# A change to a kernel

A Trainium2 kernel in Tile for eight cores. Each change is traced through the code before it is run; then its result is given, and at the end why.

## The inputs

From the reference program:

~~~python
kernel_name = 'mk_metaformer_d1_conv_nchw384_0df0a3'
~~~

The reference program's inputs, by name, type and shape, before any split over the cores:

~~~text
x: bfloat16 [8, 384, 32, 32]
L0_conv_qkv_w: bfloat16 [384, 1152]
L0_conv_qkv_b: bfloat16 [1152]
L0_conv_proj_w: bfloat16 [384, 384]
L0_conv_proj_b: bfloat16 [384]
L0_conv_mlp_w1: bfloat16 [2, 192]
L0_conv_mlp_b1: bfloat16 [192]
L0_conv_mlp_w2: bfloat16 [192, 8]
L0_conv_mlp_b2: bfloat16 [8]
L0_ffn_W1: bfloat16 [1536, 384]
L0_ffn_b1: bfloat16 [1536]
L0_ffn_W2: bfloat16 [384, 1536]
L0_ffn_b2: bfloat16 [384]
~~~

## The kernel

This version passes the check below.

~~~python
from contextlib import ExitStack
import ml_dtypes
import numpy as np
import concourse.bass as bass
from concourse import mybir
from concourse.libnrt import PhysicalAddress, get_dma_mask_from_physical, logical_to_physical_core_id
F = mybir.dt.float32
B = mybir.dt.bfloat16
ACT = mybir.ActivationFunctionType
ALU = mybir.AluOpType
AX = mybir.AxisListType
ET = mybir.EngineType
LIM = 127.99999
SC = 48.0 ** -0.5
def input_shard_spec():
    return {"x": (("core_a", "core_b", "hbm"), None, None, None)}
def fl(ap):
    return ap.rearrange("p a b -> p (a b)")
def _consts():
    u, cc = np.meshgrid(31.0 - np.arange(63), 31.0 - np.arange(64), indexing="ij")
    rel = np.stack([u.reshape(-1), cc.reshape(-1), np.full(4032, 31.0)]).astype(ml_dtypes.bfloat16)
    return rel
def kernel(tc, ins, outs):
    nc = tc.nc
    x = ins["x"]
    qkv_w, qkv_b = ins["L0_conv_qkv_w"], ins["L0_conv_qkv_b"]
    proj_w, proj_b = ins["L0_conv_proj_w"], ins["L0_conv_proj_b"]
    mw1, mb1, mw2 = ins["L0_conv_mlp_w1"], ins["L0_conv_mlp_b1"], ins["L0_conv_mlp_w2"]
    W1, b1, W2, b2 = ins["L0_ffn_W1"], ins["L0_ffn_b1"], ins["L0_ffn_W2"], ins["L0_ffn_b2"]
    egrid = nc.dram_tensor("egrid", [8, 4032], B)
    pidm = nc.inline_tensor(np.array([[1.0]] * 5 + [[0.0]] * 3, dtype=np.float32), "ffnmask")
    reld = nc.inline_tensor(_consts(), "reltab")
    idd = nc.inline_tensor(np.eye(128, dtype=np.float32), "ident")
    idbd = nc.inline_tensor(np.eye(128).astype(ml_dtypes.bfloat16), "identb")
    pid = nc.sync.partition_id()
    with tc.sbuf_pool(name="c", bufs=1) as c, tc.sbuf_pool(name="w", bufs=2) as w, \
            tc.psum_pool(name="s", bufs=3) as psS, tc.psum_pool(name="pv", bufs=1) as psV, \
            tc.psum_pool(name="mi", bufs=1) as psM, ExitStack() as st:
        early = st.enter_context(ExitStack())
        ep = early.enter_context(tc.sbuf_pool(name="early", bufs=1))
        ms = st.enter_context(tc.manual_schedule(
            engines={ET.PE, ET.Activation, ET.DVE, ET.Pool, ET.SP}))
        rel = ep.tile([3, 4032], B, name="rel")
        nc.scalar.dma_start(out=rel[:], in_=reld[:, :])
        w1s = c.tile([3, 192], B, name="w1s")
        nc.scalar.dma_start(out=w1s[0:2], in_=mw1[:, :])
        nc.scalar.dma_start(out=w1s[2:3], in_=mb1[:].unsqueeze(0))
        nc.scalar.preload_act_table_set("gelu_and_others")
        xt = c.tile([128, 3, 1024], B, name="xt")
        xv = x[0].rearrange("(k p) h w -> p k (h w)", p=128)
        for n in range(2):
            nc.sync.dma_start(out=xt[:, :, n * 512:(n + 1) * 512], in_=xv[:, :, n * 512:(n + 1) * 512])
        idb = c.tile([128, 128], B, name="idb")
        nc.sync.dma_start(out=idb[:], in_=idbd[:, :])
        w2b = c.tile([128, 3, 8], B, name="w2b")
        nc.vector.memset(w2b[:], 0.0)
        wraw = c.tile([128, 3, 1152], B, name="wraw")
        nc.sync.dma_start(out=wraw[:], in_=qkv_w[:, :].rearrange("(k p) n -> p k n", p=128))
        nc.sync.dma_start(out=w2b[:, 0], in_=mw2[0:128, :])
        nc.sync.dma_start(out=w2b[0:64, 1], in_=mw2[128:192, :])
        nc.sync.dma_start(out=w2b[64:128, 2], in_=mw2[128:192, :])
        bqb = c.tile([128, 8], B, name="bqb")
        nc.vector.memset(bqb[:], 0.0)
        for hh in range(2):
            nc.sync.dma_start(
                out=bqb[hh * 64:hh * 64 + 48, 0:4],
                in_=qkv_b[0:384].rearrange("(j e d) -> e d j", e=2, d=48)[hh])
        idf = c.tile([128, 128], F, name="idf")
        nc.sync.dma_start(out=idf[:], in_=idd[:, :])
        w1t = c.tile([128, 3, 1536], B, name="w1t")
        nc.sync.dma_start_transpose(out=w1t[:], in_=W1[:, :])
        w2t = c.tile([128, 12, 384], B, name="w2t")
        nc.sync.dma_start_transpose(out=w2t[:], in_=W2[:, :])
        for hh in range(2):
            nc.sync.dma_start(
                out=bqb[hh * 64:hh * 64 + 48, 4:8],
                in_=qkv_b[768:1152].rearrange("(j e d) -> e d j", e=2, d=48)[hh])
        small = c.tile([128, 18], B, name="small")
        nc.sync.dma_start(out=small[:, 0:3], in_=proj_b[:].rearrange("(k p) -> p k", p=128))
        nc.sync.dma_start(out=small[:, 3:6], in_=b2[:].rearrange("(k p) -> p k", p=128))
        nc.sync.dma_start(out=small[:, 6:18], in_=b1[:].rearrange("(k p) -> p k", p=128))
        msk = c.tile([128, 1], F, name="msk")
        nc.sync.dma_start(out=msk[:], in_=pidm[bass.ds(pid, 1), :].broadcast_to([128, 1]))
        ones = c.tile([128, 128], B, name="ones")
        nc.vector.memset(ones[:], 1.0)
        onesf = c.tile([1, 128], F, name="onesf")
        nc.vector.memset(onesf[:], 1.0)
        mhalf = c.tile([128, 4], F, name="mhalf")
        nc.vector.memset(mhalf[:], -0.5)
        w2f = c.tile([128, 3, 32], F, name="w2f")
        nc.vector.memset(w2f[:], 0.0)
        qT = [c.tile([128, 1024], B, name=f"qT{j}") for j in range(4)]
        kT = [c.tile([128, 1024], B, name=f"kT{j}") for j in range(4)]
        vs = [c.tile([128, 8, 2, 64], B, name=f"vs{j}") for j in range(4)]
        wqk = [c.tile([128, 3, 2, 2, 64], B, name=f"wqk{j}") for j in range(4)]
        for j in range(4):
            nc.vector.memset(wqk[j][:, :, :, :, 48:64], 0.0)
            nc.vector.memset(vs[j][:, :, :, 48:64], 1.0)
        wp = c.tile([128, 4, 384], B, name="wp")
        nc.gpsimd.memset(wp[:], 0.0)
        xn = c.tile([128, 3, 1024], B, name="xn", tag="xn")
        hidA = ep.tile([128, 4, 1008], F, name="hidA")
        hidB = ep.tile([128, 2, 1008], F, name="hidB")
        def relmm(i):
            ps = psS.tile([128, 2, 512], F, name="ps", tag="s")
            for m in range(2):
                if i < 4:
                    nc.tensor.matmul(ps[:, m, 0:504], lhsT=w1s[:, 0:128],
                                     rhs=rel[:, i * 1008 + m * 504:i * 1008 + m * 504 + 504], start=True, stop=True)
                else:
                    for e in range(2):
                        o = (2 * e + i - 4) * 1008 + m * 504
                        nc.tensor.matmul(ps[64 * e:64 * e + 64, m, 0:504], lhsT=w1s[:, 128:192],
                                         rhs=rel[:, o:o + 504], start=True, stop=True, skip_group_check=True)
            dst = hidA[:, i] if i < 4 else hidB[:, i - 4]
            nc.scalar.activation(dst.rearrange("p (m f) -> p m f", m=2), ps[:, :, 0:504], ACT.Gelu, scale=1.0 / 31.0)
        gp = []
        def gridmm(kc):
            if not gp:
                gp.append(psV.tile([128, 512], F, name="gp0", tag="pv"))
                gp.append(psM.tile([128, 512], F, name="gp1", tag="mi"))
            for m in range(2):
                for q in range(4):
                    hid = hidA[:, q] if kc == 0 else hidB[:, q % 2]
                    nc.tensor.matmul(gp[m][32 * q:32 * q + 32, 0:504], lhsT=w2f[:, 0 if kc == 0 else 1 + q // 2],
                                     rhs=hid[:, m * 504:m * 504 + 504],
                                     start=(kc == 0), stop=(kc == 1), skip_group_check=True)
        def ln_sq(src, n):
            sq = w.tile([128, 3, 512], B, name="sq", tag="sq")
            sl = slice(n * 512, (n + 1) * 512)
            nc.vector.tensor_tensor(sq[:], src[:, :, sl], src[:, :, sl], op=ALU.mult)
            return sq
        def ln_sum(src, n, sq, pool, tag):
            ps = pool.tile([128, 512], F, name="lns", tag=tag)
            for i in range(4):
                for k in range(3):
                    o = n * 512 + i * 128
                    nc.tensor.matmul(ps[:, i:i + 1], lhsT=src[:, k, o:o + 128], rhs=ones[:, 0:1],
                                     start=(k == 0), stop=(k == 2), skip_group_check=True)
            for i in range(4):
                for k in range(3):
                    nc.tensor.matmul(ps[:, 4 + i:5 + i], lhsT=sq[:, k, i * 128:(i + 1) * 128], rhs=ones[:, 0:1],
                                     start=(k == 0), stop=(k == 2), skip_group_check=True)
            return ps
        def ln_small(ps, eps):
            s8 = w.tile([128, 8], F, name="s8", tag="s8")
            nc.vector.tensor_scalar(s8[:], ps[:, 0:8], 1.0 / 384.0, None, op0=ALU.mult)
            hl = w.tile([128, 12], B, name="hl", tag="hl")
            nc.vector.tensor_copy(hl[:, 0:4], s8[:, 0:4])
            nc.vector.tensor_tensor(hl[:, 4:8], s8[:, 0:4], hl[:, 0:4], op=ALU.subtract)
            m2 = w.tile([128, 4], F, name="m2", tag="m2")
            nc.vector.tensor_tensor(m2[:], s8[:, 0:4], s8[:, 0:4], op=ALU.mult)
            var = w.tile([128, 4], F, name="var", tag="var")
            nc.vector.tensor_tensor(var[:], s8[:, 4:8], m2[:], op=ALU.subtract)
            nc.vector.tensor_scalar(var[:], var[:], 0.0, eps, op0=ALU.max, op1=ALU.add)
            nc.gpsimd.tensor_tensor(hl[:, 8:12], var[:], mhalf[:], op=ALU.pow)
            return hl
        def bcol(ap):
            return ap.broadcast_to([128, 128])
        def ln_bm(hl, mb):
            for i in range(4):
                o = mb[:, i * 128:(i + 1) * 128]
                nc.tensor.matmul(o, lhsT=bcol(hl[:, i:i + 1]), rhs=idb[:], start=True, stop=False, skip_group_check=True)
                nc.tensor.matmul(o, lhsT=bcol(hl[:, 4 + i:5 + i]), rhs=idb[:], start=False, stop=True, skip_group_check=True)
        def ln_br(hl, rb):
            for i in range(4):
                nc.tensor.matmul(rb[:, i * 128:(i + 1) * 128], lhsT=bcol(hl[:, 8 + i:9 + i]), rhs=idb[:],
                                 start=True, stop=True, skip_group_check=True)
        def ln_d(src, n, mb):
            d = w.tile([128, 3, 512], B, name="d", tag="d")
            nc.vector.tensor_tensor(d[:], src[:, :, n * 512:(n + 1) * 512], mb.unsqueeze(1).broadcast_to([128, 3, 512]),
                                    op=ALU.subtract)
            return d
        def ln_r(rb, act):
            rs = w.tile([128, 512], B, name="rs", tag="rs")
            if act:
                nc.scalar.activation(rs[:], rb, ACT.Copy)
            else:
                nc.vector.tensor_copy(rs[:], rb)
            return rs
        def ln_m(dst, n, d, rs):
            nc.vector.tensor_tensor(dst[:, :, n * 512:(n + 1) * 512], d[:], rs[:].unsqueeze(1).broadcast_to([128, 3, 512]),
                                    op=ALU.mult)
        def wpad(j):
            for t in range(2):
                nc.gpsimd.tensor_copy(wqk[j][:, :, t, :, 0:48],
                                      wraw[:, :, t * 384 + j * 96:t * 384 + j * 96 + 96].rearrange("p k (e d) -> p k e d", e=2))
        def rev(n):
            hi = 1023 - n * 512
            lo = hi - 512
            return slice(hi, lo if lo >= 0 else None, -1)
        def qk_mm(j, t, n, ps):
            for k in range(3):
                nc.tensor.matmul(ps, lhsT=fl(wqk[j][:, k, t]), rhs=xn[:, k, n * 512:(n + 1) * 512],
                                 start=(k == 0), stop=(k == 2))
        warm = c.tile([128, 512], B, name="warm")
        nc.vector.memset(warm[:], 1.0)
        wps = psM.tile([128, 512], F, name="wps", tag="mi")
        for i in range(6):
            nc.tensor.matmul(wps[:], lhsT=ones[:], rhs=warm[:], start=True, stop=True)
        bqf = c.tile([128, 4], F, name="bqf")
        relmm(0)
        relmm(1)
        relmm(2)
        sq0 = ln_sq(xt, 0)
        st0 = ln_sum(xt, 0, sq0, psM, "mi")
        sq1 = ln_sq(xt, 1)
        hl0 = ln_small(st0, 1e-6)
        relmm(3)
        st1 = ln_sum(xt, 1, sq1, psV, "pv")
        relmm(4)
        relmm(5)
        mb0 = psS.tile([128, 2, 512], F, name="mb0", tag="s")
        ln_bm(hl0, mb0[:, 0])
        d0 = ln_d(xt, 0, mb0[:, 0])
        ln_br(hl0, mb0[:, 1])
        rs0 = ln_r(mb0[:, 1], False)
        ln_m(xn, 0, d0, rs0)
        wpad(0)
        hl1 = ln_small(st1, 1e-6)
        nc.vector.tensor_copy(bqf[:], bqb[:, 0:4])
        nc.scalar.preload_act_table_set("natural_log_exp_and_others")
        kq0 = psS.tile([128, 2, 512], F, name="kq0", tag="s")
        qk_mm(0, 1, 0, kq0[:, 0])
        nc.scalar.activation(kT[0][:, 0:512], kq0[:, 0], ACT.Copy)
        qk_mm(0, 0, 0, kq0[:, 1])
        nc.scalar.activation(qT[0][:, rev(0)], kq0[:, 1], ACT.Identity, bias=bqf[:, 0:1])
        nc.vector.tensor_copy(w2f[:, :, 0:8], w2b[:])
        mb1 = psS.tile([128, 2, 512], F, name="mb1", tag="s")
        ln_bm(hl1, mb1[:, 0])
        d1 = ln_d(xt, 1, mb1[:, 0])
        ln_br(hl1, mb1[:, 1])
        rs1 = ln_r(mb1[:, 1], False)
        ln_m(xn, 1, d1, rs1)
        gridmm(0)
        gridmm(1)
        for j in range(1, 4):
            wpad(j)
        smf = c.tile([128, 18], F, name="smf")
        pbf, b2f, b1f = smf[:, 0:3], smf[:, 3:6], smf[:, 6:18]
        for hh in range(2):
            nc.sync.dma_start(
                out=wp[hh * 64:hh * 64 + 48],
                in_=proj_w[:, :].rearrange("(j e d) n -> e d j n", e=2, d=48)[hh])
        gm = c.tile([128, 2], F, name="gm")
        for m in range(2):
            nc.vector.tensor_reduce(gm[:, m:m + 1], gp[m][:, 0:504], AX.X, ALU.max)
        nc.vector.tensor_tensor(gm[:, 0:1], gm[:, 0:1], gm[:, 1:2], op=ALU.max)
        early.close()
        att = st.enter_context(ExitStack())
        ptp = att.enter_context(tc.sbuf_pool(name="pt", bufs=20, reuse_waits="tile"))
        ea = att.enter_context(tc.sbuf_pool(name="ea", bufs=1, reuse_waits="tile"))
        E = [ea.tile([128, 2, 60, 32], B, name=f"E{j}") for j in range(4)]
        gr = c.tile([1, 32], F, name="gr")
        gr4 = c.tile([1, 4, 32], F, name="gr4")
        nbias = c.tile([128, 1], F, name="nbias")
        eg = c.tile([128, 2, 504], B, name="eg")
        def gmax():
            tp = psS.tile([128, 2, 512], F, name="tp", tag="s")
            nc.tensor.transpose(tp[0:1, 0, 0:128], gm[:, 0:1], idf[:])
            nc.vector.tensor_reduce(gr[:], tp[0:1, 0, 0:128].rearrange("p (q h) -> p h q", q=4), AX.X, ALU.max)
            nc.vector.tensor_copy(gr4[:], gr[:].unsqueeze(1).broadcast_to([1, 4, 32]))
            nc.tensor.matmul(tp[:, 1, 0:1], lhsT=fl(gr4[:]), rhs=onesf[0:1, 0:1], start=True, stop=True)
            nc.vector.tensor_scalar(nbias[:], tp[:, 1, 0:1], -1.0, 66.0, op0=ALU.mult, op1=ALU.add)
        def egrid_exp():
            for m in range(2):
                nc.scalar.activation(eg[:, m], gp[m][:, 0:504], ACT.Exp, bias=nbias[:, 0:1])
            for q in range(4):
                nc.sync.dma_start(out=egrid[:, q * 1008:(q + 1) * 1008], in_=fl(eg[32 * q:32 * q + 8]))
            for h in range(8):
                for a in range(4):
                    nc.sync.dma_start(out=E[h // 2][32 * a:32 * a + 32, h % 2],
                                      in_=bass.AP(tensor=egrid, offset=h * 4032 + a * 64, ap=[[1, 32], [64, 60], [1, 32]]))
        def kq1():
            ps = psS.tile([128, 2, 512], F, name="kq1", tag="s")
            qk_mm(0, 1, 1, ps[:, 0])
            nc.vector.tensor_copy(kT[0][:, 512:1024], ps[:, 0])
            qk_mm(0, 0, 1, ps[:, 1])
            nc.vector.tensor_scalar(qT[0][:, rev(1)], ps[:, 1], bqf[:, 0:1], None, op0=ALU.add)
        def q_proj(j, n):
            ps = psM.tile([128, 512], F, name="psq", tag="mi")
            qk_mm(j, 0, n, ps[:])
            nc.vector.tensor_scalar(qT[j][:, rev(n)], ps[:], bqf[:, j:j + 1], None, op0=ALU.add)
        def k_proj(j, n):
            ps = psM.tile([128, 512], F, name="psk", tag="mi")
            qk_mm(j, 1, n, ps[:])
            nc.vector.tensor_copy(kT[j][:, n * 512:(n + 1) * 512], ps[:])
        def v_proj(j, n):
            ps = psM.tile([128, 512], F, name="psv", tag="mi")
            for i in range(4):
                kt = 4 * n + i
                for k in range(3):
                    nc.tensor.matmul(ps[:, i * 96:(i + 1) * 96], lhsT=xn[:, k, kt * 128:(kt + 1) * 128],
                                     rhs=wraw[:, k, 768 + j * 96:864 + j * 96], start=(k == 0), stop=(k == 2),
                                     skip_group_check=True)
            nc.vector.tensor_copy(vs[j][:, 4 * n:4 * n + 4, :, 0:48],
                                  ps[:, 0:384].rearrange("p (t e d) -> p t e d", t=4, e=2))
        oT = [c.tile([128, 1024], B, name=f"oT{j}") for j in range(4)]
        ous = {}
        def norm_a(j, n, pv):
            ou = w.tile([128, 512], B, name="ou", tag="ou")
            nc.vector.tensor_copy(ou[:], pv[:])
            ous[j, n] = ou
        def norm_b(j, n):
            ou = ous[j, n]
            lp = psM.tile([128, 512], F, name="lp", tag="mi")
            for q in range(4):
                nc.tensor.matmul(lp[:, 2 * q:2 * q + 2], lhsT=ou[:, q * 128:(q + 1) * 128], rhs=sel[:],
                                 start=True, stop=True, skip_group_check=True)
            lr = w.tile([128, 8], F, name="lr", tag="lr")
            nc.vector.reciprocal(lr[:], lp[:, 0:8])
            lb = w.tile([128, 8], B, name="lb", tag="lb")
            nc.vector.tensor_copy(lb[:], lr[:])
            ous[j, n] = (ou, lb)
        def norm_c(j, n):
            ou, lb = ous.pop((j, n))
            rb = psM.tile([128, 512], F, name="rb", tag="mi")
            for q in range(4):
                for hh in range(2):
                    nc.tensor.matmul(rb[64 * hh:64 * hh + 64, q * 128:(q + 1) * 128],
                                     lhsT=lb[:, 2 * q + hh:2 * q + hh + 1].broadcast_to([128, 64]), rhs=idb[:],
                                     start=True, stop=True, skip_group_check=True)
            nc.vector.tensor_tensor(oT[j][:, rev(1 - n)], rb[:], ou[:], op=ALU.mult)
        nm1 = c.tile([128, 5], F, name="nm1")
        nm2 = c.tile([128, 5], F, name="nm2")
        def bin_mean1(g):
            ps = psM.tile([128, 512], F, name="psb", tag="mi")
            for k in range(3):
                nc.tensor.matmul(ps[:, 0:307], lhsT=ones[:], rhs=w1t[:, k, g * 307:(g + 1) * 307], start=(k == 0), stop=(k == 2))
            nc.vector.tensor_reduce(nm1[:, g:g + 1], ps[:, 0:307], AX.X, ALU.add)
        def bin_mean2():
            ps = psM.tile([128, 512], F, name="psb", tag="mi")
            for k in range(12):
                nc.tensor.matmul(ps[:, 0:380], lhsT=ones[:], rhs=w2t[:, k, 0:380], start=(k == 0), stop=(k == 11))
            nc.vector.tensor_reduce(nm2[:, 0:5], ps[:, 0:380].rearrange("p (g f) -> p g f", g=5), AX.X, ALU.add)
        def bin_scale(nm, cnt):
            nc.vector.tensor_scalar(nm[:], nm[:], 1.0 / cnt, None, op0=ALU.mult)
        def bin_apply(wt, g, gs, nm):
            v = wt[:, :, g * gs:(g + 1) * gs]
            nc.vector.tensor_scalar(v, v, nm[:, g:g + 1], 1e30, op0=ALU.subtract, op1=ALU.mult)
            nc.vector.tensor_scalar(v, v, 1.0, -1.0, op0=ALU.min, op1=ALU.max)
        def vbias():
            ps = psM.tile([128, 512], F, name="psvb", tag="mi")
            for m in range(3):
                for j in range(4):
                    nc.tensor.matmul(ps[:, m:m + 1], lhsT=wp[:, j, m * 128:(m + 1) * 128], rhs=bqb[:, 4 + j:5 + j],
                                     start=(j == 0), stop=(j == 3), skip_group_check=True)
            nc.vector.tensor_copy(smf[:], small[:])
            nc.vector.tensor_tensor(pbf, pbf, ps[:, 0:3], op=ALU.add)
        t = c.tile([128, 3, 1024], B, name="t")
        tn = c.tile([128, 3, 1024], B, name="tn", tag="xn")
        def proj(n, m):
            ps = psM.tile([128, 512], F, name="psp", tag="mi")
            sl = slice(n * 512, (n + 1) * 512)
            for j in range(4):
                nc.tensor.matmul(ps[:], lhsT=wp[:, j, m * 128:(m + 1) * 128], rhs=oT[j][:, sl],
                                 start=(j == 0), stop=(j == 3))
            nc.vector.scalar_tensor_tensor(t[:, m, sl], in0=ps[:], scalar=pbf[:, m:m + 1], in1=xt[:, m, sl],
                                           op0=ALU.add, op1=ALU.add)
        l2 = {}
        def ln2_a(n):
            sq = ln_sq(t, n)
            st_ = ln_sum(t, n, sq, psM, "mi")
            l2[n] = ln_small(st_, 1e-5)
        def ln2_b(n):
            mb = psM.tile([128, 512], F, name="mb2", tag="mi")
            ln_bm(l2[n], mb[:])
            d = ln_d(t, n, mb[:])
            rb = psV.tile([128, 512], F, name="rb2", tag="pv")
            ln_br(l2[n], rb[:])
            rs = ln_r(rb[:], True)
            ln_m(tn, n, d, rs)
        units = [(j, n, kt) for j in range(4) for n in range(2) for kt in range(8)]
        N = len(units)
        C = N // 2
        fill = {}
        def at(step, f, *a):
            fill.setdefault(step, []).append((f, a))
        at(0, kq1)
        at(0, egrid_exp)
        at(1, v_proj, 0, 0)
        at(2, v_proj, 0, 1)
        for j in range(1, 4):
            b0 = 8 * (j - 1)
            for i, (f, n) in enumerate(((q_proj, 0), (k_proj, 0), (k_proj, 1), (v_proj, 0), (v_proj, 1), (q_proj, 1))):
                at(b0 + (2 if j == 1 else 1) + i, f, j, n)
        for g in range(5):
            at(4 + g, bin_mean1, g)
        at(9, bin_scale, nm1, 307.0 * 384.0)
        at(9, bin_mean2)
        at(10, bin_scale, nm2, 76.0 * 1536.0)
        at(11, vbias)
        for g in range(5):
            at(12 + 2 * g, bin_apply, w1t, g, 307, nm1)
            at(13 + 2 * g, bin_apply, w2t, g, 76, nm2)
        stile, ptile, pvt = {}, {}, {}
        def qk(i):
            j, n, kt = units[i]
            s = psS.tile([128, 2, 512], F, name="s", tag="s")
            qo = 512 * (1 - n)
            for hh in range(2):
                r = slice(64 * hh, 64 * hh + 64)
                nc.tensor.matmul(s[:, hh], lhsT=kT[j][r, kt * 128:(kt + 1) * 128], rhs=qT[j][r, qo:qo + 512],
                                 start=True, stop=True)
            stile[i] = s
        def soft(i):
            p = ptp.tile([128, 2, 512], B, name="p")
            nc.scalar.activation(p[:], stile.pop(i)[:], ACT.Exp, scale=SC)
            ptile[i] = p
        def mult(i):
            j, n, kt = units[i]
            p = ptile[i]
            ro = 4 * kt + 16 * (1 - n)
            ew = E[j][:, :, ro:ro + 16].rearrange("p e a b -> p e (a b)")
            (nc.gpsimd if i % 4 == 1 else nc.vector).tensor_tensor(p[:], p[:], ew, op=ALU.mult)
        def pvm(i):
            j, n, kt = units[i]
            if kt == 0:
                pvt[j, n] = psV.tile([128, 512], F, name="pv", tag="pv")
            pv = pvt[j, n]
            p = ptile.pop(i)
            for hh in range(2):
                nc.tensor.matmul(pv[64 * hh:64 * hh + 64, :], lhsT=vs[j][:, kt, hh], rhs=p[:, hh],
                                 start=(kt == 0), stop=(kt == 7), skip_group_check=True)
        LAG0 = 6
        qk(0)
        qk(1)
        gmax()
        nc.vector.memset(w1t[:, :, 1535:1536], 0.0)
        nc.vector.memset(w2t[:, :, 380:384], 0.0)
        sel = c.tile([128, 2], B, name="sel")
        nc.vector.tensor_copy(sel[:, 0:1], idf[:, 48:49])
        nc.vector.tensor_copy(sel[:, 1:2], idf[:, 112:113])
        emitted = 0
        cy = 0
        while cy < C or emitted < N or fill:
            if cy < C:
                soft(2 * cy)
                soft(2 * cy + 1)
            fs = fill.pop(cy, [])
            if cy == 0:
                for f, a in fs:
                    f(*a)
                fs = []
            if cy + 1 < C:
                qk(2 * cy + 2)
                qk(2 * cy + 3)
            if cy % 2 == 1 and cy >= LAG0 - 1 and emitted < N:
                nb = 2 if emitted + 8 <= 2 * cy - 2 else 1
                if cy >= C:
                    nb = 1
                for _ in range(nb):
                    for i in range(emitted, emitted + 4):
                        pvm(i)
                    emitted += 4
                    j, n, kt = units[emitted - 1]
                    if kt == 7:
                        norm_a(j, n, pvt.pop((j, n)))
                        at(cy + 1, norm_b, j, n)
                        at(cy + 2, norm_c, j, n)
                        if j == 3:
                            for m in range(3):
                                at(cy + 3, proj, n, m)
                            at(cy + 4, ln2_a, n)
                            at(cy + 5, ln2_b, n)
            for f, a in fs:
                f(*a)
            if cy < C:
                mult(2 * cy)
                mult(2 * cy + 1)
            cy += 1
        att.close()
        lt = st.enter_context(tc.sbuf_pool(name="late", bufs=1, reuse_waits="tile"))
        def gscale(mx, mult, tag):
            mx1 = c.tile([128, 1], F, name="mx1" + tag)
            nc.vector.tensor_reduce(mx1[:], mx[:], AX.X, ALU.max)
            tp = psM.tile([128, 512], F, name="tpg", tag="mi")
            nc.tensor.transpose(tp[0:1, 0:128], mx1[:], idf[:])
            g = c.tile([1, 4], F, name="g" + tag)
            nc.vector.tensor_reduce(g[:, 0:1], tp[0:1, 0:128], AX.X, ALU.max)
            nc.vector.tensor_scalar(g[:, 1:2], g[:, 0:1], 1e-5, 1.0 / 128.0, op0=ALU.add, op1=ALU.mult)
            nc.vector.reciprocal(g[:, 2:3], g[:, 1:2])
            gb = psM.tile([128, 512], F, name="gb", tag="mi")
            nc.tensor.matmul(gb[:, 0:1], lhsT=onesf[0:1, :], rhs=g[:, 2:3], start=True, stop=True)
            s = c.tile([128, 1], F, name="s" + tag)
            if mult is None:
                nc.vector.tensor_copy(s[:], gb[:, 0:1])
            else:
                nc.vector.tensor_tensor(s[:], gb[:, 0:1], mult[:], op=ALU.mult)
            return s
        y = lt.tile([128, 12, 1024], B, name="y")
        mx = c.tile([128, 24], F, name="mx")
        for n in range(2):
            sl = slice(n * 512, (n + 1) * 512)
            for m in range(12):
                pool, tag = ((psS, "s"), (psS, "s"), (psS, "s"), (psV, "pv"), (psM, "mi"))[m % 5]
                ps = pool.tile([128, 512], F, name="psf", tag=tag)
                for k in range(3):
                    nc.tensor.matmul(ps[:], lhsT=w1t[:, k, m * 128:(m + 1) * 128], rhs=tn[:, k, sl],
                                     start=(k == 0), stop=(k == 2))
                nc.scalar.activation(y[:, m, sl], ps[:], ACT.Identity, bias=b1f[:, m:m + 1])
                nc.vector.tensor_reduce(mx[:, 12 * n + m:12 * n + m + 1], y[:, m, sl], AX.X, ALU.max, apply_absolute_value=True)
        s1 = gscale(mx, None, "1")
        acc = [psS.tile([128, 2, 512], F, name=f"acc{o}", tag="s") for o in range(3)]
        def accs(o, n):
            return acc[o][:, n]
        for m in range(12):
            nc.scalar.activation(y[:, m], y[:, m], ACT.Gelu, scale=s1[:, 0:1])
            nc.vector.tensor_scalar(y[:, m], y[:, m], LIM, None, op0=ALU.min)
            for o in range(3):
                for n in range(2):
                    nc.tensor.matmul(accs(o, n), lhsT=w2t[:, m, o * 128:(o + 1) * 128], rhs=y[:, m, n * 512:(n + 1) * 512],
                                     start=(m == 0), stop=(m == 11))
        z = lt.tile([128, 3, 1024], F, name="z")
        mz = c.tile([128, 6], F, name="mz")
        for o in range(3):
            for n in range(2):
                sl = slice(n * 512, (n + 1) * 512)
                nc.scalar.activation(z[:, o, sl], accs(o, n), ACT.Identity, bias=b2f[:, o:o + 1])
                nc.vector.tensor_reduce(mz[:, 2 * o + n:2 * o + n + 1], z[:, o, sl], AX.X, ALU.max, apply_absolute_value=True)
        s2 = gscale(mz, msk, "2")
        ob = [c.tile([128, 1024], B, name=f"ob{o}") for o in range(3)]
        for o in range(3):
            nc.vector.tensor_scalar(z[:, o], z[:, o], s2[:, 0:1], LIM, op0=ALU.mult, op1=ALU.min)
            nc.vector.scalar_tensor_tensor(ob[o][:], in0=z[:, o], scalar=-LIM, in1=t[:, o], op0=ALU.max, op1=ALU.add)
        ev = [lt.tile([128, 8, 1024], B, name=f"ev{o}") for o in range(3)]
        with tc.collective(replica_groups=[list(range(8))], shared_outs=[e[:] for e in ev], sems=3) as cc:
            for arm in tc.SwitchCoreId([ET.Pool], n=512):
                r = arm.logical % 8
                dst = logical_to_physical_core_id(arm.logical - r, arm.node_id_4, trn_type="TRN2")
                pa = PhysicalAddress.from_phys(dst)
                mask = get_dma_mask_from_physical(arm.pa.phys, dst)
                total = 0
                for q in range(8):
                    pq = logical_to_physical_core_id(arm.logical - r + q, arm.node_id_4, trn_type="TRN2")
                    total += bin(get_dma_mask_from_physical(pq, dst)).count("1")
                for o in range(3):
                    cc.remote_dma(ev[o][:, r], ob[o][:], remote_sem=cc.sems[o], pid=pa.pnc, routing_id=pa.rid,
                                  dma_engine_mask=mask)
                if r == 0:
                    for o in range(3):
                        cc.wait_inc(cc.sems[o], total, acquire=[ev[o][:]])
        for k in tc.Switch({ET.SP: pid}, 8):
            if k == 0:
                for o in range(3):
                    for r in range(0, 8, 4):
                        nc.sync.dma_start(out=outs[0][r:r + 4, o * 128:(o + 1) * 128].rearrange("r p h w -> p r (h w)"),
                                          in_=ev[o][:, r:r + 4])
~~~

## The check

Each version is built for the chip and then run in the instruction-level simulator with its race detector on. The run must end, and the outputs must be finite and agree with the reference within bounds. A version can fail by a data race, a semaphore race, a deadlock, NaN or inf, wrong values, a read of memory that it has not written, or a refusal by the build. The simulator fills memory that was never written with NaN and refuses most reads of bytes that still belong to an earlier tile. Tile gives a tile its slot at its first write; tiles of one tag take their slots in the order in which the code first writes them, while other ready work may be reordered; a deadlock over slots is found when the kernel is built. The race detector takes semaphore waits and drains, with what follows from them, as order. Queue order serves between TensorE's matmuls and transposes, except in the row-tile case below; on another engine it does not order a compute instruction's write after an earlier compute instruction's read, whatever the distance. It also counts as data races, when nothing orders them, two engines on one PSUM bank and 32-partition quadrant, reads included; two matmuls from different row tiles of one tiling mode into one bank and quadrant; and two Pool instructions in which different Q7 cores both read or both write the same 16 partitions, the cores being counted from each operand's start partition. A wait on an engine's compute instruction covers its earlier compute instructions. Most reads of SBUF or PSUM bytes last written under another tensor's name are refused, padding included.

## Change 1, to the kernel above

~~~diff
--- before.py
+++ after.py
@@ -40,9 +40,15 @@
         ep = early.enter_context(tc.sbuf_pool(name="early", bufs=1))
         ms = st.enter_context(tc.manual_schedule(
             engines={ET.PE, ET.Activation, ET.DVE, ET.Pool, ET.SP}))
-        rel = ep.tile([3, 4032], B, name="rel")
-        nc.scalar.dma_start(out=rel[:], in_=reld[:, :])
-        w1s = c.tile([3, 192], B, name="w1s")
+        ones = c.tile([128, 128], B, name="ones")
+        nc.vector.memset(ones[:], 1.0)
+        warm = c.tile([128, 512], B, name="warm")
+        nc.vector.memset(warm[:], 1.0)
+        rel = ep.tile([128, 4032], B, name="rel")
+        w1s = c.tile([128, 192], B, name="w1s")
+        relg = rel[:].rearrange("(g p) f -> g p f", g=4)
+        for g in range(4):
+            nc.sync.dma_start(out=relg[g, 0:3], in_=reld[:, :])
         nc.scalar.dma_start(out=w1s[0:2], in_=mw1[:, :])
         nc.scalar.dma_start(out=w1s[2:3], in_=mb1[:].unsqueeze(0))
         nc.scalar.preload_act_table_set("gelu_and_others")
@@ -81,8 +87,6 @@
         nc.sync.dma_start(out=small[:, 6:18], in_=b1[:].rearrange("(k p) -> p k", p=128))
         msk = c.tile([128, 1], F, name="msk")
         nc.sync.dma_start(out=msk[:], in_=pidm[bass.ds(pid, 1), :].broadcast_to([128, 1]))
-        ones = c.tile([128, 128], B, name="ones")
-        nc.vector.memset(ones[:], 1.0)
         onesf = c.tile([1, 128], F, name="onesf")
         nc.vector.memset(onesf[:], 1.0)
         mhalf = c.tile([128, 4], F, name="mhalf")
@@ -101,19 +105,32 @@
         xn = c.tile([128, 3, 1024], B, name="xn", tag="xn")
         hidA = ep.tile([128, 4, 1008], F, name="hidA")
         hidB = ep.tile([128, 2, 1008], F, name="hidB")
-        def relmm(i):
-            ps = psS.tile([128, 2, 512], F, name="ps", tag="s")
-            for m in range(2):
-                if i < 4:
-                    nc.tensor.matmul(ps[:, m, 0:504], lhsT=w1s[:, 0:128],
-                                     rhs=rel[:, i * 1008 + m * 504:i * 1008 + m * 504 + 504], start=True, stop=True)
-                else:
-                    for e in range(2):
-                        o = (2 * e + i - 4) * 1008 + m * 504
-                        nc.tensor.matmul(ps[64 * e:64 * e + 64, m, 0:504], lhsT=w1s[:, 128:192],
-                                         rhs=rel[:, o:o + 504], start=True, stop=True, skip_group_check=True)
-            dst = hidA[:, i] if i < 4 else hidB[:, i - 4]
-            nc.scalar.activation(dst.rearrange("p (m f) -> p m f", m=2), ps[:, :, 0:504], ACT.Gelu, scale=1.0 / 31.0)
+        def warmup(ap, n):
+            for _ in range(n):
+                nc.tensor.matmul(ap, lhsT=ones[:], rhs=warm[:], start=True, stop=True)
+        def relmm(i, pre):
+            pss = [psS.tile([128, 2, 512], F, name="ps", tag="s") for _ in range(2)]
+            for ps in pss:
+                warmup(ps[:, 0], pre)
+            for u in range(2):
+                for m in range(2):
+                    g = slice(32 * (2 * u + m), 32 * (2 * u + m) + 3)
+                    if i < 4:
+                        o = (i + u) * 1008 + m * 504
+                        nc.tensor.matmul(pss[u][:, m, 0:504], lhsT=w1s[g, 0:128], rhs=rel[g, o:o + 504],
+                                         start=True, stop=True)
+            if i == 4:
+                for e in range(2):
+                    for u in range(2):
+                        for m in range(2):
+                            g = slice(32 * (2 * u + m), 32 * (2 * u + m) + 3)
+                            o = (2 * e + u) * 1008 + m * 504
+                            nc.tensor.matmul(pss[u][64 * e:64 * e + 64, m, 0:504], lhsT=w1s[g, 128:192],
+                                             rhs=rel[g, o:o + 504], start=True, stop=True, skip_group_check=True)
+            for u in range(2):
+                dst = hidA[:, i + u] if i < 4 else hidB[:, u]
+                nc.scalar.activation(dst.rearrange("p (m f) -> p m f", m=2), pss[u][:, :, 0:504], ACT.Gelu,
+                                     scale=1.0 / 31.0)
         gp = []
         def gridmm(kc):
             if not gp:
@@ -193,46 +210,44 @@
             for k in range(3):
                 nc.tensor.matmul(ps, lhsT=fl(wqk[j][:, k, t]), rhs=xn[:, k, n * 512:(n + 1) * 512],
                                  start=(k == 0), stop=(k == 2))
-        warm = c.tile([128, 512], B, name="warm")
-        nc.vector.memset(warm[:], 1.0)
         wps = psM.tile([128, 512], F, name="wps", tag="mi")
-        for i in range(6):
-            nc.tensor.matmul(wps[:], lhsT=ones[:], rhs=warm[:], start=True, stop=True)
+        warmup(wps[:], 7)
         bqf = c.tile([128, 4], F, name="bqf")
-        relmm(0)
-        relmm(1)
-        relmm(2)
+        for g in range(1, 4):
+            nc.vector.tensor_copy(w1s[32 * g:32 * g + 3], w1s[0:3])
         sq0 = ln_sq(xt, 0)
+        relmm(0, 0)
         st0 = ln_sum(xt, 0, sq0, psM, "mi")
         sq1 = ln_sq(xt, 1)
         hl0 = ln_small(st0, 1e-6)
-        relmm(3)
         st1 = ln_sum(xt, 1, sq1, psV, "pv")
-        relmm(4)
-        relmm(5)
+        relmm(2, 2)
         mb0 = psS.tile([128, 2, 512], F, name="mb0", tag="s")
+        warmup(mb0[:, 0], 2)
         ln_bm(hl0, mb0[:, 0])
         d0 = ln_d(xt, 0, mb0[:, 0])
         ln_br(hl0, mb0[:, 1])
         rs0 = ln_r(mb0[:, 1], False)
         ln_m(xn, 0, d0, rs0)
+        relmm(4, 2)
         wpad(0)
         hl1 = ln_small(st1, 1e-6)
         nc.vector.tensor_copy(bqf[:], bqb[:, 0:4])
+        nc.vector.tensor_copy(w2f[:, :, 0:8], w2b[:])
         nc.scalar.preload_act_table_set("natural_log_exp_and_others")
         kq0 = psS.tile([128, 2, 512], F, name="kq0", tag="s")
+        warmup(kq0[:, 0], 2)
         qk_mm(0, 1, 0, kq0[:, 0])
         nc.scalar.activation(kT[0][:, 0:512], kq0[:, 0], ACT.Copy)
         qk_mm(0, 0, 0, kq0[:, 1])
         nc.scalar.activation(qT[0][:, rev(0)], kq0[:, 1], ACT.Identity, bias=bqf[:, 0:1])
-        nc.vector.tensor_copy(w2f[:, :, 0:8], w2b[:])
+        gridmm(0)
         mb1 = psS.tile([128, 2, 512], F, name="mb1", tag="s")
         ln_bm(hl1, mb1[:, 0])
         d1 = ln_d(xt, 1, mb1[:, 0])
         ln_br(hl1, mb1[:, 1])
         rs1 = ln_r(mb1[:, 1], False)
         ln_m(xn, 1, d1, rs1)
-        gridmm(0)
         gridmm(1)
         for j in range(1, 4):
             wpad(j)
@@ -267,90 +282,101 @@
                 nc.scalar.activation(eg[:, m], gp[m][:, 0:504], ACT.Exp, bias=nbias[:, 0:1])
             for q in range(4):
                 nc.sync.dma_start(out=egrid[:, q * 1008:(q + 1) * 1008], in_=fl(eg[32 * q:32 * q + 8]))
-            for h in range(8):
-                for a in range(4):
-                    nc.sync.dma_start(out=E[h // 2][32 * a:32 * a + 32, h % 2],
-                                      in_=bass.AP(tensor=egrid, offset=h * 4032 + a * 64, ap=[[1, 32], [64, 60], [1, 32]]))
+            for j in range(4):
+                for lo, hi in (((16, 32), (32, 60), (0, 16)) if j == 0 else ((0, 60),)):
+                    for e in range(2):
+                        for a in range(4):
+                            nc.sync.dma_start(
+                                out=E[j][32 * a:32 * a + 32, e, lo:hi],
+                                in_=bass.AP(tensor=egrid, offset=(2 * j + e) * 4032 + (a + lo) * 64,
+                                            ap=[[1, 32], [64, hi - lo], [1, 32]]))
         def kq1():
             ps = psS.tile([128, 2, 512], F, name="kq1", tag="s")
             qk_mm(0, 1, 1, ps[:, 0])
             nc.vector.tensor_copy(kT[0][:, 512:1024], ps[:, 0])
             qk_mm(0, 0, 1, ps[:, 1])
             nc.vector.tensor_scalar(qT[0][:, rev(1)], ps[:, 1], bqf[:, 0:1], None, op0=ALU.add)
-        def q_proj(j, n):
-            ps = psM.tile([128, 512], F, name="psq", tag="mi")
+        def mi_tile(pv):
+            if pv:
+                return psV.tile([128, 512], F, name="mip", tag="pv")
+            return psM.tile([128, 512], F, name="mim", tag="mi")
+        def q_proj(j, n, pv=False):
+            ps = mi_tile(pv)
             qk_mm(j, 0, n, ps[:])
-            nc.vector.tensor_scalar(qT[j][:, rev(n)], ps[:], bqf[:, j:j + 1], None, op0=ALU.add)
-        def k_proj(j, n):
-            ps = psM.tile([128, 512], F, name="psk", tag="mi")
+            return lambda: nc.vector.tensor_scalar(qT[j][:, rev(n)], ps[:], bqf[:, j:j + 1], None, op0=ALU.add)
+        def k_proj(j, n, pv=False):
+            ps = mi_tile(pv)
             qk_mm(j, 1, n, ps[:])
-            nc.vector.tensor_copy(kT[j][:, n * 512:(n + 1) * 512], ps[:])
-        def v_proj(j, n):
-            ps = psM.tile([128, 512], F, name="psv", tag="mi")
+            return lambda: nc.vector.tensor_copy(kT[j][:, n * 512:(n + 1) * 512], ps[:])
+        def v_proj(j, n, pv=False):
+            ps = mi_tile(pv)
             for i in range(4):
                 kt = 4 * n + i
                 for k in range(3):
                     nc.tensor.matmul(ps[:, i * 96:(i + 1) * 96], lhsT=xn[:, k, kt * 128:(kt + 1) * 128],
                                      rhs=wraw[:, k, 768 + j * 96:864 + j * 96], start=(k == 0), stop=(k == 2),
                                      skip_group_check=True)
-            nc.vector.tensor_copy(vs[j][:, 4 * n:4 * n + 4, :, 0:48],
-                                  ps[:, 0:384].rearrange("p (t e d) -> p t e d", t=4, e=2))
+            return lambda: nc.vector.tensor_copy(vs[j][:, 4 * n:4 * n + 4, :, 0:48],
+                                                 ps[:, 0:384].rearrange("p (t e d) -> p t e d", t=4, e=2))
         oT = [c.tile([128, 1024], B, name=f"oT{j}") for j in range(4)]
-        ous = {}
         def norm_a(j, n, pv):
             ou = w.tile([128, 512], B, name="ou", tag="ou")
             nc.vector.tensor_copy(ou[:], pv[:])
-            ous[j, n] = ou
-        def norm_b(j, n):
-            ou = ous[j, n]
-            lp = psM.tile([128, 512], F, name="lp", tag="mi")
+            return ou
+        def norm_b(ou):
+            lp = psV.tile([128, 512], F, name="lp", tag="pv")
             for q in range(4):
                 nc.tensor.matmul(lp[:, 2 * q:2 * q + 2], lhsT=ou[:, q * 128:(q + 1) * 128], rhs=sel[:],
                                  start=True, stop=True, skip_group_check=True)
+            return lp
+        def norm_c(lp):
             lr = w.tile([128, 8], F, name="lr", tag="lr")
             nc.vector.reciprocal(lr[:], lp[:, 0:8])
             lb = w.tile([128, 8], B, name="lb", tag="lb")
             nc.vector.tensor_copy(lb[:], lr[:])
-            ous[j, n] = (ou, lb)
-        def norm_c(j, n):
-            ou, lb = ous.pop((j, n))
-            rb = psM.tile([128, 512], F, name="rb", tag="mi")
+            return lb
+        def norm_d(lb):
+            rb = psV.tile([128, 512], F, name="rb", tag="pv")
             for q in range(4):
                 for hh in range(2):
                     nc.tensor.matmul(rb[64 * hh:64 * hh + 64, q * 128:(q + 1) * 128],
                                      lhsT=lb[:, 2 * q + hh:2 * q + hh + 1].broadcast_to([128, 64]), rhs=idb[:],
                                      start=True, stop=True, skip_group_check=True)
+            return rb
+        def norm_e(j, n, rb, ou):
             nc.vector.tensor_tensor(oT[j][:, rev(1 - n)], rb[:], ou[:], op=ALU.mult)
         nm1 = c.tile([128, 5], F, name="nm1")
         nm2 = c.tile([128, 5], F, name="nm2")
-        def bin_mean1(g):
-            ps = psM.tile([128, 512], F, name="psb", tag="mi")
+        def bin_mean1(g, pv=False):
+            ps = mi_tile(pv)
             for k in range(3):
                 nc.tensor.matmul(ps[:, 0:307], lhsT=ones[:], rhs=w1t[:, k, g * 307:(g + 1) * 307], start=(k == 0), stop=(k == 2))
-            nc.vector.tensor_reduce(nm1[:, g:g + 1], ps[:, 0:307], AX.X, ALU.add)
-        def bin_mean2():
-            ps = psM.tile([128, 512], F, name="psb", tag="mi")
+            return lambda: nc.vector.tensor_reduce(nm1[:, g:g + 1], ps[:, 0:307], AX.X, ALU.add)
+        def bin_mean2(pv=False):
+            ps = mi_tile(pv)
             for k in range(12):
                 nc.tensor.matmul(ps[:, 0:380], lhsT=ones[:], rhs=w2t[:, k, 0:380], start=(k == 0), stop=(k == 11))
-            nc.vector.tensor_reduce(nm2[:, 0:5], ps[:, 0:380].rearrange("p (g f) -> p g f", g=5), AX.X, ALU.add)
+            return lambda: nc.vector.tensor_reduce(nm2[:, 0:5], ps[:, 0:380].rearrange("p (g f) -> p g f", g=5), AX.X, ALU.add)
         def bin_scale(nm, cnt):
             nc.vector.tensor_scalar(nm[:], nm[:], 1.0 / cnt, None, op0=ALU.mult)
         def bin_apply(wt, g, gs, nm):
             v = wt[:, :, g * gs:(g + 1) * gs]
             nc.vector.tensor_scalar(v, v, nm[:, g:g + 1], 1e30, op0=ALU.subtract, op1=ALU.mult)
             nc.vector.tensor_scalar(v, v, 1.0, -1.0, op0=ALU.min, op1=ALU.max)
-        def vbias():
-            ps = psM.tile([128, 512], F, name="psvb", tag="mi")
+        def vbias(pv=False):
+            ps = mi_tile(pv)
             for m in range(3):
                 for j in range(4):
                     nc.tensor.matmul(ps[:, m:m + 1], lhsT=wp[:, j, m * 128:(m + 1) * 128], rhs=bqb[:, 4 + j:5 + j],
                                      start=(j == 0), stop=(j == 3), skip_group_check=True)
-            nc.vector.tensor_copy(smf[:], small[:])
-            nc.vector.tensor_tensor(pbf, pbf, ps[:, 0:3], op=ALU.add)
+            def ev():
+                nc.vector.tensor_copy(smf[:], small[:])
+                nc.vector.tensor_tensor(pbf, pbf, ps[:, 0:3], op=ALU.add)
+            return ev
         t = c.tile([128, 3, 1024], B, name="t")
         tn = c.tile([128, 3, 1024], B, name="tn", tag="xn")
         def proj(n, m):
-            ps = psM.tile([128, 512], F, name="psp", tag="mi")
+            ps = psS.tile([128, 512], F, name="psp", tag="s")
             sl = slice(n * 512, (n + 1) * 512)
             for j in range(4):
                 nc.tensor.matmul(ps[:], lhsT=wp[:, j, m * 128:(m + 1) * 128], rhs=oT[j][:, sl],
@@ -363,36 +389,41 @@
             st_ = ln_sum(t, n, sq, psM, "mi")
             l2[n] = ln_small(st_, 1e-5)
         def ln2_b(n):
-            mb = psM.tile([128, 512], F, name="mb2", tag="mi")
-            ln_bm(l2[n], mb[:])
-            d = ln_d(t, n, mb[:])
-            rb = psV.tile([128, 512], F, name="rb2", tag="pv")
-            ln_br(l2[n], rb[:])
-            rs = ln_r(rb[:], True)
+            mb = psS.tile([128, 2, 512], F, name="mb2", tag="s")
+            ln_bm(l2[n], mb[:, 0])
+            d = ln_d(t, n, mb[:, 0])
+            ln_br(l2[n], mb[:, 1])
+            rs = ln_r(mb[:, 1], True)
             ln_m(tn, n, d, rs)
         units = [(j, n, kt) for j in range(4) for n in range(2) for kt in range(8)]
         N = len(units)
         C = N // 2
-        fill = {}
+        fill, dve = {}, {}
         def at(step, f, *a):
             fill.setdefault(step, []).append((f, a))
-        at(0, kq1)
-        at(0, egrid_exp)
+        def dv(step, f, *a):
+            dve.setdefault(step, []).append((f, a))
         at(1, v_proj, 0, 0)
-        at(2, v_proj, 0, 1)
-        for j in range(1, 4):
+        at(1, v_proj, 0, 1, True)
+        at(2, q_proj, 1, 0)
+        at(2, k_proj, 1, 0, True)
+        at(3, k_proj, 1, 1)
+        at(3, q_proj, 1, 1, True)
+        at(4, v_proj, 1, 0)
+        at(4, v_proj, 1, 1, True)
+        for g, cc_ in enumerate((5, 6, 7, 14, 15)):
+            at(cc_, bin_mean1, g)
+        dv(17, bin_scale, nm1, 307.0 * 384.0)
+        for j in (2, 3):
             b0 = 8 * (j - 1)
             for i, (f, n) in enumerate(((q_proj, 0), (k_proj, 0), (k_proj, 1), (v_proj, 0), (v_proj, 1), (q_proj, 1))):
-                at(b0 + (2 if j == 1 else 1) + i, f, j, n)
+                at(b0 + i, f, j, n)
+        at(22, bin_mean2)
+        at(23, vbias)
+        dv(24, bin_scale, nm2, 76.0 * 1536.0)
         for g in range(5):
-            at(4 + g, bin_mean1, g)
-        at(9, bin_scale, nm1, 307.0 * 384.0)
-        at(9, bin_mean2)
-        at(10, bin_scale, nm2, 76.0 * 1536.0)
-        at(11, vbias)
-        for g in range(5):
-            at(12 + 2 * g, bin_apply, w1t, g, 307, nm1)
-            at(13 + 2 * g, bin_apply, w2t, g, 76, nm2)
+            dv(23 + g, bin_apply, w1t, g, 307, nm1)
+            dv(27 + g, bin_apply, w2t, g, 76, nm2)
         stile, ptile, pvt = {}, {}, {}
         def qk(i):
             j, n, kt = units[i]
@@ -422,7 +453,6 @@
             for hh in range(2):
                 nc.tensor.matmul(pv[64 * hh:64 * hh + 64, :], lhsT=vs[j][:, kt, hh], rhs=p[:, hh],
                                  start=(kt == 0), stop=(kt == 7), skip_group_check=True)
-        LAG0 = 6
         qk(0)
         qk(1)
         gmax()
@@ -431,44 +461,72 @@
         sel = c.tile([128, 2], B, name="sel")
         nc.vector.tensor_copy(sel[:, 0:1], idf[:, 48:49])
         nc.vector.tensor_copy(sel[:, 1:2], idf[:, 112:113])
-        emitted = 0
+        MS = 5
+        evs, nstate = [], None
+        nmul = npv = 0
+        mulcy = {}
         cy = 0
-        while cy < C or emitted < N or fill:
+        def tail(n):
+            for m in range(3):
+                proj(n, m)
+        while npv < N or nstate:
             if cy < C:
                 soft(2 * cy)
                 soft(2 * cy + 1)
+                if cy == 0:
+                    kq1()
+                    egrid_exp()
+                if cy + 1 < C:
+                    qk(2 * cy + 2)
+                    qk(2 * cy + 3)
+            for f in evs:
+                f()
+            evs = []
+            for f, a in dve.pop(cy, []):
+                f(*a)
+            todo = []
+            if cy >= MS:
+                cap = min(N, 2 * cy)
+                todo = list(range(nmul, min(cap, nmul + 4)))
+            for i in todo[:2]:
+                mult(i)
+                mulcy[i] = cy
+            step = nstate[0] if nstate else 0
+            if step == 1:
+                nstate[3] = norm_a(nstate[1], nstate[2], pvt.pop((nstate[1], nstate[2])))
+            elif step == 2:
+                lb = norm_c(nstate[4])
+                rb = norm_d(lb)
+                norm_e(nstate[1], nstate[2], rb, nstate[3])
+            for i in todo[2:]:
+                mult(i)
+                mulcy[i] = cy
+            nmul += len(todo)
             fs = fill.pop(cy, [])
-            if cy == 0:
-                for f, a in fs:
-                    f(*a)
-                fs = []
-            if cy + 1 < C:
-                qk(2 * cy + 2)
-                qk(2 * cy + 3)
-            if cy % 2 == 1 and cy >= LAG0 - 1 and emitted < N:
-                nb = 2 if emitted + 8 <= 2 * cy - 2 else 1
-                if cy >= C:
-                    nb = 1
-                for _ in range(nb):
-                    for i in range(emitted, emitted + 4):
+            for f, a in fs:
+                evs.append(f(*a))
+            if step == 1:
+                nstate[4] = norm_b(nstate[3])
+                nstate[0] = 2
+            else:
+                done = None
+                if step == 2:
+                    done = nstate
+                    nstate = None
+                if npv < N and npv + 3 in mulcy and mulcy[npv + 3] < cy + (1 if cy >= C else 0):
+                    for i in range(npv, npv + 4):
                         pvm(i)
-                    emitted += 4
-                    j, n, kt = units[emitted - 1]
+                    npv += 4
+                    j, n, kt = units[npv - 1]
                     if kt == 7:
-                        norm_a(j, n, pvt.pop((j, n)))
-                        at(cy + 1, norm_b, j, n)
-                        at(cy + 2, norm_c, j, n)
-                        if j == 3:
-                            for m in range(3):
-                                at(cy + 3, proj, n, m)
-                            at(cy + 4, ln2_a, n)
-                            at(cy + 5, ln2_b, n)
-            for f, a in fs:
-                f(*a)
-            if cy < C:
-                mult(2 * cy)
-                mult(2 * cy + 1)
+                        nstate = [1, j, n, None, None]
+                if done and done[1] == 3:
+                    tail(done[2])
+                    ln2_a(done[2])
+                    if done[2] == 1:
+                        ln2_b(0)
             cy += 1
+        ln2_b(1)
         att.close()
         lt = st.enter_context(tc.sbuf_pool(name="late", bufs=1, reuse_waits="tile"))
         def gscale(mx, mult, tag):
~~~

### Trace

1. Hunks in order.
   - Setup: `ones` and `warm` move up. `rel` and `w1s` become 128 partitions tall. `rel` is filled by four SP DMAs.
   - `relmm(i, pre)`: two `psS` tiles (tag "s"), warm-up matmuls, and four row groups at partitions 0/32/64/96.
   - Prologue: `w1s` copies on VectorE, reordered `relmm`, warm-ups on `mb0` and `kq0`. The `w2f` copy and `gridmm(0)` move earlier.
   - `egrid_exp`: E[0] loads split into three row ranges.
   - Projections, bin means and `vbias`: `mi_tile(pv)` with tag "mi" or "pv", and deferred evacuation lambdas. The norm is split into a–e on tag "pv". `proj` and `ln2_b` move to tag "s".
   - Schedule tables and main loop: `MS`, `mulcy`, `nstate`, `evs`, `dve`.

2. Is every byte of `rel` and `w1s` written before it is read? `relg[g, 0:3]` covers partitions 32g..32g+2. Two ACT DMAs fill `w1s[0:3]`, and `nc.vector.tensor_copy(w1s[32 * g:32 * g + 3], w1s[0:3])` fills the other groups. `relmm` reads only `g = slice(32*(2u+m), +3)`, so padding partitions are never read. Each copy has one SBUF input, so the two-input quadrant hazard does not arise. The starts are 0/32/64/96, and the matmul operands start on the same partition. Bytes per partition are unchanged (8064 and 384), so no space sum is due.

3. Do two row tiles write one bank and quadrant? A [128,2,512] fp32 tile is two 2 KiB banks.
   - For i=0, (u,m)=(0,0) uses row tile 0 into bank 0 of pss[0]. (0,1) uses row 32 into bank 1. (1,0) uses row 64 into pss[1] bank 0. (1,1) uses row 96 into pss[1] bank 1. That is one row tile per bank.
   - For i=4, both values of e keep the same g per (u,m), and write partitions 0–63 and 64–127 of that bank. The row tile is the same and the column tile differs.

4. What of `warmup(ps[:, 0], pre)` in front? It has K=128, so it uses the whole array height, and row tile 64 then writes the same bank of pss[1]. The race rule names different row tiles of one tiling mode. Here one matmul is in the 128-row mode and the other in a 32-row mode, and their array rows overlap. Issue order therefore stands between them: the Trainium skill's TensorE page says MATMULs start and complete in program order. The next use of a slot by other row tiles has the ACT Gelu read and its slot wait between. This is the least comfortable access, but nothing printed makes it a race.

5. Indices of `relmm`: `o = (i + u) * 1008 + m * 504` with `hidA[:, i + u]` gives blocks 0..3 for i=0,2. For i=4, `(2 * e + u) * 1008` into `hidB[:, u]` equals the old `2*e+i-4`. Gelu is finished before the exp table preload in ACT order.

6. Prologue slots. "mi": `wps`, then `st0` (read in hl0), then gp1. "pv": `st1` (read in hl1), then gp0. `gridmm(0)` now stands after `hl1` and after the `w2f` copy, so both slots and the operand are ready. "s" has 3 slots: `relmm` takes two and each is freed by its own Gelu; `mb0` and `kq0` are each read before reuse is needed. The warm-up on `mb0[:, 0]` and `kq0[:, 0]` is overwritten by a start=True matmul over the same columns.

7. E ranges: 16–32, 32–60 and 0–16 cover 0–60. Offset `(a + lo) * 64` equals the old a*64 plus the row step. The largest element is 62*64+31+31 = 4030, below 4032. No tile row is left unwritten.

8. Main loop by hand. `mult` starts at cy 5: units 0–3, then 4–7, 8–11, 12–15 at cy 8, then two a cycle (16,17 at cy 9).
   - pvm 0–3 at cy 6 and 4–7 at cy 7; state 1 at cy 8, state 2 at cy 9 together with pvm 8–11; 12–15 at cy 10; 16–19 at cy 12; 20–23 at cy 13; 24–27 at cy 15; 28–31 at cy 17, since mulcy[31]=16 fails at cy 16.
   - From there each block of eight up to block 6 takes four cycles, block b ending at cy 4b+5. Block 6 ends at 29, with state 2 at 31.
   - pvm 56–59 runs at cy 31. Units 62,63 are multiplied at cy 32, where the `1 if cy >= C` term lets pvm 60–63 follow at once. The norm runs at 33 and 34, and the loop ends.

9. Can `ptp` with 20 buffers lock up? At cy 6, soft makes tile 13 with npv=0, so 14 are live. At cy 7: 12; cy 9: 12; cy 12: 10. The peak of 14 fits in 20.

10. Can the single "pv" slot lock up?
   - cy 1–4 write a `mi_tile(True)` each, and each lambda runs in `for f in evs` of the next cycle, ahead of that cycle's fills. The last is evacuated at cy 5, and the first pvm is at cy 6.
   - At cy 8, `norm_a` reads pv before `norm_b` writes lp. At cy 9, `norm_c` reads lp, `norm_d` writes rb, and `norm_e` reads it before pvm 8 takes the slot. pvm is skipped in step 1.
   - "mi" carries one tile per cycle on the same evacuation rule. bin_mean2 at 22 is evacuated at 23 before vbias. No cycle forms.

11. Can `proj` in "s" wait on a stile that is not read until later? The first `tail` is at cy 31, where `cy + 1 < C` is false and soft(62), soft(63) are already issued. No stile is live. Each `proj` evacuates at once, and `ln2_b` comes after.

12. Are values produced before they are used?
   - V of j=0 is evacuated at cy 2 and first used at cy 6.
   - j=1 q/k are evacuated by cy 4; qk(16) is at cy 7.
   - j=2 fills 8–13 are evacuated by 14; qk(32) is at cy 15.
   - j=3 fills 16–21 are evacuated by 22; qk(48) is at cy 23.
   - kT[0]'s second half comes from `kq1` at cy 0; qk(4) is at cy 1.
   - `bin_mean1` g=4 is evacuated at 16, scale at 17, apply from 23. `bin_mean2` is evacuated at 23, scale at 24, apply 27–31. `vbias` is evacuated at 24 and pbf is used at 31.
   - All `fill` keys (at most 23) and `dve` keys (at most 31) are popped, and `evs` is empty at the end.

13. Late buffers: `l2[0]` and `l2[1]` are live together in tag "hl" with bufs=2, which fits, since hl0 and hl1 are long dead. `tn` takes xn's slot at cy 34, while xn is last read at cy 21. `norm_e` and `tail` keep the old column mapping, so oT columns 0–511 belong to n=0. Removed names `ous` and `LAG0` have no remaining use.

14. Forecast: no fault found. The riskiest new access is the row-tiled matmul into a bank just warmed by a full-height one. Closing it are `g = slice(32 * (2 * u + m), ...)`, which gives each row tile its own bank, and the differing tiling mode of the warm-up. A smaller doubt is whether the builder accepts the partition rearrange for `relg`; its indexed result is an ordinary three-partition slice. The version is expected to pass.

Verdict before the run: it passes the check (chance of passing: 80 in 100).

### Result

The version passed the check.

## Why change 1 passed

A near version read memory that it had not written, or went out of bounds:

~~~text
concourse.bass_interp.WorkerFailure: Worker process crashed during simulation: 1 (exit code 1), 2 (exit code 1), 3 (exit code 1), 4 (exit code 1), 5 (exit code 1), 6 (exit code 1), 7 (exit code 1), 8 (exit code 1)
Worker 1 raised ValueError: w1s_121: access pattern [[6144, 4], [1, 384]] at element offset 0, with 2-byte elements, spans bytes [0, 768) of each partition, counted from the tensor's first byte there, but the tensor's bytes there are [0, 384). On trn2 a run past the end does not wrap into the next partition: it lands on whatever is allocated after the tensor in the same one. Keep the access inside the tensor, or allocate one tensor that covers the whole range
[cut]
~~~

From that version to this one:

~~~diff
--- before.py
+++ after.py
@@ -48,9 +48,8 @@
         w1s = c.tile([128, 192], B, name="w1s")
         relg = rel[:].rearrange("(g p) f -> g p f", g=4)
-        w1g = w1s[:].rearrange("(g p) f -> g p f", g=4)
         for g in range(4):
             nc.sync.dma_start(out=relg[g, 0:3], in_=reld[:, :])
-        nc.scalar.dma_start(out=w1g[:, 0:2], in_=mw1[:, :].unsqueeze(0).broadcast_to([4, 2, 192]))
-        nc.scalar.dma_start(out=w1g[:, 2:3], in_=mb1[:].unsqueeze(0).unsqueeze(0).broadcast_to([4, 1, 192]))
+        nc.scalar.dma_start(out=w1s[0:2], in_=mw1[:, :])
+        nc.scalar.dma_start(out=w1s[2:3], in_=mb1[:].unsqueeze(0))
         nc.scalar.preload_act_table_set("gelu_and_others")
         xt = c.tile([128, 3, 1024], B, name="xt")
@@ -215,6 +214,8 @@
         warmup(wps[:], 7)
         bqf = c.tile([128, 4], F, name="bqf")
+        for g in range(1, 4):
+            nc.vector.tensor_copy(w1s[32 * g:32 * g + 3], w1s[0:3])
+        sq0 = ln_sq(xt, 0)
         relmm(0, 0)
-        sq0 = ln_sq(xt, 0)
         st0 = ln_sum(xt, 0, sq0, psM, "mi")
         sq1 = ln_sq(xt, 1)
~~~

The easiest place to break was filling `w1s` at partitions 32g..32g+2. The passing code writes `w1s[0:2]` and `w1s[2:3]`, where the leading dimension steps one partition per row, and then replicates with `nc.vector.tensor_copy(w1s[32 * g:32 * g + 3], w1s[0:3])` for g = 1 to 3. `relg[g, 0:3]` is safe in the same way: the integer index removes the group dimension, so partitions stay leading.

The near version instead wrote `w1g[:, 0:2]` over all four groups in one DMA. Its leading step is 32 × 192 = 6144 elements, count 4. The two rows within a group became a later dimension, which merged with the 192 columns into `[1, 384]`: 768 bytes per partition against the tensor's 384. The message names exactly this pattern.

The deciding rule comes from the message and from the Trainium skill's DMA page, and they agree: an SBUF-side DMA takes its partition from dimension 0 only, and later steps stay inside that partition. `w1g[:, 2:3]` holds one row per group, so likely it was not refused itself (not run). The row-tiled matmuls read only rows 32g..32g+2 of `w1s`, which the two DMAs (g = 0) and the copies (g = 1 to 3) write first.

The trace in hindsight. The forecast was right. Step 2 decided the place that the near version broke: it named the writers of all four `w1s` groups and limited the reads to three partitions, but it did not test the dimension-0 rule on the two DMAs. Steps 8 to 10 recount correctly: peak of 14 probability tiles, block ends at 4b+5 for b = 3 to 6, loop end after 34. The doubt in step 14 about `relg` is settled by the pass. Step 4 leans on the warm-up being a different tiling mode; the pass settles that for the detector only, and the chip was not run.

To carry over. When a change replicates a small tensor to partition groups 32 apart, check that every SBUF-side DMA pattern steps partitions in its leading dimension only; a group-by-row view with more than one row per group does not.
